# A change to a kernel

A Trainium2 kernel in Tile. Each change is traced through the code before it is run; then its result is given, and at the end why.

## The inputs

From the reference program:

~~~python
kernel_name = 'mk_conv_preact_d2_conv_nchw32_4fd965'
def setup_inputs(seed: int = 0):
    np.random.seed(seed)
    _w = jnp.asarray
    def _rec_inputs():
        import jax
        import jax.numpy as jnp
        _gk = jax.random.key(seed)
        x = -0.00033 + 1 * jax.random.normal(jax.random.fold_in(_gk, 1), (8, 32, 252, 252), jnp.float32)
        return x
    x = _rec_inputs()
    def _L0_conv_setup():
        import jax, jax.numpy as jnp
        import numpy as np
        key = jax.random.key(seed)
        k1, k2 = jax.random.split(key)
        x = jax.random.normal(k1, (8, 32, 252, 252), dtype=jnp.float32)
        weight = jax.random.normal(k2, (32, 32, 5, 5), dtype=jnp.float32)
        return {'x': x, 'weight': weight}
    _L0_conv_all = _L0_conv_setup()
    _L0_conv_in = {k: v for k, v in _L0_conv_all.items() if k in ('weight', )}
    del _L0_conv_all
    def _L1_conv_setup():
        import jax, jax.numpy as jnp
        import numpy as np
        key = jax.random.key(seed)
        k1, k2 = jax.random.split(key)
        x = jax.random.normal(k1, (8, 32, 252, 252), dtype=jnp.float32)
        weight = jax.random.normal(k2, (32, 32, 5, 5), dtype=jnp.float32)
        return {'x': x, 'weight': weight}
    _L1_conv_all = _L1_conv_setup()
    _L1_conv_in = {k: v for k, v in _L1_conv_all.items() if k in ('weight', )}
    del _L1_conv_all
    return {
        "x": x,
        "L0_conv_weight": _L0_conv_in["weight"],
        "L1_conv_weight": _L1_conv_in["weight"],
    }
~~~

## The kernel

This version passes the check below. Parts that the changes do not touch are left out, as marked.

~~~python
from contextlib import ExitStack
import concourse.bass as bass
import concourse.tile as tile
from concourse import mybir
from concourse.masks import make_identity
from concourse._compat import with_exitstack
F32 = mybir.dt.float32
BF16 = mybir.dt.bfloat16
AF = mybir.ActivationFunctionType
ALU = mybir.AluOpType
AX = mybir.AxisListType
E = mybir.EngineType
P = 128
Q = 32
EPS = 1e-5
SLOT = 15.3
@with_exitstack
def tile_conv_preact_x2(ctx: ExitStack, tc: tile.TileContext, x: bass.AP, w0: bass.AP, w1: bass.AP, out: bass.AP):
    nc = tc.nc
    B, C, H, W = x.shape
    K = w0.shape[1]
    assert (C, K, H, W) == (32, 5, 252, 252)
    NB = H // 2
    NT = 4
    ROWS = 4 * NT
    NCH = 8
    WIN = (NB + 2, NB + 3)
    WOUT = (NB, NB + 1)
    WMAX = WIN[1]
    NPIX = NB * NB
    PIECE = 1134
    NPIECE = NPIX // PIECE
    NU = 6 * 3 * P
    const = ctx.enter_context(tc.tile_pool(name="const", bufs=1))
    xpool = ctx.enter_context(tc.tile_pool(name="xpool", bufs=2))
    spool = ctx.enter_context(tc.tile_pool(name="spool", bufs=2))
    ypool = ctx.enter_context(tc.tile_pool(name="ypool", bufs=9))
    tpool = ctx.enter_context(tc.tile_pool(name="tpool", bufs=2))
    vpool = ctx.enter_context(tc.tile_pool(name="vpool", bufs=1))
    cpool = ctx.enter_context(tc.tile_pool(name="cpool", bufs=1))
    wpool = ctx.enter_context(tc.tile_pool(name="wpool", bufs=3))
    opool = ctx.enter_context(tc.tile_pool(name="opool", bufs=2))
    small = ctx.enter_context(tc.tile_pool(name="small", bufs=2))
    dram = ctx.enter_context(tc.tile_pool(name="dram", bufs=1, space=bass.MemoryType.DRAM))
    psum = ctx.enter_context(tc.tile_pool(name="psum", bufs=1, space=bass.MemoryType.PSUM))
    V, A, G, T, S = nc.vector, nc.scalar, nc.gpsimd, nc.tensor, nc.sync
    stt = V.scalar_tensor_tensor
    table = []
    def at(t: float, fn, *args, **kw):
        table.append((t, len(table), fn, args, kw))
    m24 = [psum.tile([P, 512], F32, tag=f"m{k}", name=f"m{k}") for k in (2, 4)]
    pairs13 = [psum.tile([P, 512], F32, tag=f"pairs{k}", name=f"pairs{k}") for k in (1, 3)]
    sums05 = psum.tile([P, 2, 512], F32, tag="sums05", name="sums05")
    extra = psum.tile([P, 2, 512], F32, tag="extra", name="extra")
    def open_sums():
        for bank in [t[:, e] for e in range(2) for t in (sums05, extra)] + pairs13:
            for q in range(4):
                T.matmul(bank[:, q * P : (q + 1) * P], ident, ident, start=(q == 0), stop=True, skip_group_check=True)
    def quad(cp: int, rp: int) -> slice:
        q = 2 * cp + rp
        return slice(q * Q, (q + 1) * Q)
    quads = [(cp, rp) for cp in range(2) for rp in range(2)]
    halves = [slice(0, 64), slice(64, 128)]
    def runs(rows):
        got = []
        for i, r in enumerate(rows):
            if got and r == got[-1][1] + 2 * got[-1][2]:
                got[-1][2] += 1
            else:
                got.append([i, r, 1])
        return got
    def image_row(r: int) -> int:
        if r < 0:
            return -r if r == -1 else 0
        return {252: 250, 253: 249, 254: 2, 255: 3, 256: 3}.get(r, r)
    xs, xtail = {}, {}
    def load(b: int, c: int, lo: int, n: int):
        if lo == ROWS:
            xtail[b] = small.tile([P, 2, 256], F32, tag="xtail", bufs=1, name=f"xtail_{b}")
        elif lo == 0:
            xs[b, c] = xpool.tile([P, ROWS, 256], F32, tag="xs", name=f"xs_{b}_{c}")
        t = xtail[b] if lo == ROWS else xs[b, c][:, lo : lo + n]
        q0 = c * ROWS + lo
        for cp, rp in quads[: 2 if once(b, c) else 4]:
            rows = [image_row(2 * (q0 + i) - 3 + rp) for i in range(n)]
            for i, r, m in runs(rows):
                S.dma_start(t[quad(cp, rp), i : i + m, 1 - cp : 1 - cp + W], x[b, :, r : r + 2 * m - 1 : 2, :])
    def borders(b: int, c: int, lo: int, n: int):
        t = xtail[b] if lo == ROWS else xs[b, c][:, lo : lo + n]
        G.tensor_copy(t[0:64, :, 0:255:254], t[0:64, :, 2:251:248])
        if once(b, c):
            G.tensor_copy(t[0:64, :, 253:254], t[0:64, :, 251:252])
            G.tensor_copy(t[0:64, :, 255:256], t[0:64, :, 3:4])
        else:
            G.tensor_copy(t[64:128, :, 252:253], t[64:128, :, 250:251])
            G.tensor_copy(t[64:128, :, 254:255], t[64:128, :, 2:3])
    def even_columns(b: int, c: int, lo: int, n: int):
        t = xs[b, c][:, lo : lo + n]
        copy = V.tensor_copy if (b, c, lo) == (0, 2, 2) else A.copy
        copy(t[64:128, :, 0:256:2], t[0:64, :, 1:256:2])
    def once(b: int, c: int) -> bool:
        return c != NCH - 1 and (c != 1 if b > 1 else c != 3 if b else True)
    def copied_late(b: int, c: int) -> bool:
        return once(b, c) and (b > 1 or (b == 1 and c > 3))
    def parts(b: int, c: int):
        if once(b, c):
            return ((0, 10), (10, 6)) if (b, c) == (0, 0) else ((0, 2), (2, 14))
        return ((0, ROWS),) + (((ROWS, 2),) if c == NCH - 1 else ())
    ident = const.tile([P, P], F32, tag="ident", name="ident")
    member = const.tile([P, C // 2], F32, tag="member", name="member")
    member2 = const.tile([P, C // 2], F32, tag="member2", name="member2")
    avg = {}
    coef = const.tile([P, 2], F32, tag="coef", name="coef")
    eye = const.tile([P, Q], F32, tag="eye", name="eye")
    resid = const.tile([P, 6, Q], F32, tag="resid", name="resid")
    def matrices():
        avg_yy = const.tile([P, 4, C // 2, 2], F32, tag="avg_yy", name="avg_yy")
        avg_sy = const.tile([P, 4, C // 2, 2], F32, tag="avg_sy", name="avg_sy")
        avg_ss = const.tile([P, C // 2, 8], F32, tag="avg_ss", name="avg_ss")
# ... lines 120 to 131 left out
        avg["ss"] = avg_ss.rearrange("p g j -> p (g j)")
        for i, v in enumerate((1.0, 6.0)):
            V.memset(coef[:, i : i + 1], v)
    GR = ((0.25, -1 / 6, -1 / 6, 1 / 24, 1 / 24, 0.0), (0.0, -1 / 6, 1 / 6, 1 / 12, -1 / 12, 0.0))
    def residual():
        gr = const.tile([P, 6], F32, tag="gr", name="gr")
        for cp, rp in quads:
            for k in range(6):
                G.memset(gr[quad(cp, rp), k : k + 1], GR[1 - rp][k])
        V.tensor_reduce(eye, ident.rearrange("p (q o) -> p o q", o=Q), axis=AX.X, op=ALU.add)
        for k in range(6):
            V.tensor_scalar(resid[:, k, :], eye, gr[:, k : k + 1], None, ALU.mult)
    stats, norm = {}, {}
    def begin_sums(b: int, l: int):
        n = (NPIECE, 3 * NCH)[l]
        stats[b, l] = (
            small.tile([P, 2 + l, n], F32, tag=f"acc{l}", name=f"acc_{b}_{l}"),
            small.tile([P, 1], F32, tag=f"negk{l}", name=f"negk_{b}_{l}"),
        )
        if l == 1:
            G.memset(stats[b, l][0], 0.0)
    def first_sum(b: int, l: int, i: int, n: int, src, junk, reduce: bool = False):
        if i == 0:
            begin_sums(b, l)
        acc, negk = stats[b, l]
        if reduce:
            V.tensor_reduce(acc[:, 0, i : i + 1], src, axis=AX.X, op=ALU.add)
        else:
            A.activation(junk, src, AF.Identity, accum_out=acc[:, 0, i : i + 1])
        if i == 0:
            A.activation(negk, acc[:, 0, 0:1], AF.Copy, scale=-1.0 / n)
    def second_sum(b: int, l: int, i: int, src, junk):
        acc, negk = stats[b, l]
        A.activation(junk, src, AF.Square, bias=negk, accum_out=acc[:, 1, i : i + 1])
    pieces = {}
    def load_piece(b: int, i: int):
        src = x[b].rearrange("ch h w -> (ch h w)").rearrange("(p n) -> p n", p=P)
        if b == 0:
            t = ypool.tile([P, PIECE], F32, tag="y", name=f"st_{b}_{i}")
        else:
            t = spool.tile([P, PIECE], F32, tag="st", name=f"st_{b}_{i}")
        parts = 3 if (b, i) == (0, NPIECE - 1) else 1
        m = PIECE // parts
        for j in range(parts):
            S.dma_start(t[:, j * m : (j + 1) * m], src[:, i * PIECE + j * m : i * PIECE + (j + 1) * m])
        pieces[b, i] = t
    def piece_sums(b: int, i: int, reduce: bool = False):
        t = pieces.pop((b, i))
        first_sum(b, 0, i, PIECE, t, t, reduce)
        second_sum(b, 0, i, t, t)
    SUMMED = (0, 3, 6, 8, 11)
    OTHERS = tuple(i for i in range(NPIECE) if i not in SUMMED)
    bn = vpool.tile([P, 3 * len(OTHERS), 6], F32, tag="sdiff", name="bn")
    bn_sums = const.tile([P, 6], F32, tag="bn_sums", name="bn_sums")
    def first_sums(i: int):
        t = pieces[0, i]
        if i in SUMMED:
            j = SUMMED.index(i)
            junk = vpool.tile([P, PIECE], BF16, tag="t13", name=f"junk_0_{i}")
            first_sum(0, 0, j, PIECE, t, junk)
            second_sum(0, 0, j, t, junk)
        else:
            j, n = OTHERS.index(i), PIECE // 3
            for k in range(3):
                V.bn_stats(bn[:, 3 * j + k, :], t[:, k * n : (k + 1) * n])
    def summed_moments():
        n, f = len(SUMMED) * PIECE, len(SUMMED) / NPIECE
        acc, negk = stats[0, 0]
        tot = tiny("tot", 0, 0, 3)[:, 0:2]
# ... lines 201 to 209 left out
    def other_moments():
        V.bn_aggr(bn_sums[:, 3:5], bn)
    def first_mean():
        f = len(OTHERS) / NPIECE
        mva, nvara = chain[0, 0]
        ba = bn_sums[:, 3:5]
        diff = bn_sums[:, 5:6]
        V.tensor_sub(diff, ba[:, 0:1], mva[:, 0:1])
        mv = tiny("mv", 0, 0, 2)
        stt(mv[:, 0:1], diff, f, mva[:, 0:1], ALU.mult, ALU.add)
        chain[0, 0] = [mv, nvara, diff, ba]
    def first_variance():
        f = len(OTHERS) / NPIECE
        mv, nvara, diff, ba, pm = chain[0, 0]
        sq = tiny("sq", 0, 0)
        stt(sq, diff, -f * (1 - f), diff, ALU.mult, ALU.mult)
        nvar = tiny("nvar", 0, 0)
        stt(nvar, ba[:, 1:2], -f, nvara, ALU.mult, ALU.add)
        V.tensor_add(nvar, nvar, sq)
        chain[0, 0] = [mv, nvar, pm]
    def root_table():
        t = tiny("std", 0, 0)
        A.activation(t, coef[:, 0:1], AF.Sqrt)
    def tiny(name: str, b: int, l: int, n: int = 1):
        return small.tile([P, n], F32, tag=name, name=f"{name}_{b}_{l}")
# ... lines 235 to 248 left out
    def group_mean(b: int, l: int):
        mv = chain[b, l][0]
        pm = m24[0][:, 509:511]
        T.matmul(pm[:, 0:1], avg[("ss", "yy")[l]], mv[:, 0:1], start=True, stop=True)
        if l == 0:
            T.matmul(pm[:, 1:2], avg["sy"], mv[:, 0:1], start=True, stop=True)
        chain[b, l].append(pm)
# ... lines 256 to 268 left out
    def group_var(b: int, l: int):
        pv = m24[0][:, 511:512]
        T.matmul(pv, avg[("sy", "yy")[l]], chain[b, l][0], start=True, stop=True)
        chain[b, l] = [pv]
    def variance(b: int, l: int):
        var = tiny("var", b, l)
        V.tensor_scalar(var, chain[b, l][0], EPS, None, ALU.add)
        std = tiny("std", b, l)
        A.activation(std, var, AF.Sqrt)
        chain[b, l] = [var, std]
    def inverse(b: int, l: int):
        var, std = chain.pop((b, l))
        inv = tiny("inv", b, l)
        V.reciprocal(inv, std)
        fix = tiny("fix", b, l)
        V.tensor_mul(fix, inv, inv)
        V.tensor_mul(fix, fix, var)
        V.tensor_scalar(fix, fix, -0.5, 1.5, ALU.mult, ALU.add)
        rstd = tiny(f"rstd{l}", b, l)
        V.tensor_mul(rstd, inv, fix)
        norm[b, l][0] = rstd
    def finish_stats(b: int, l: int, *times):
        for t, fn in zip(times, (moments, group_mean, deviations, group_var, variance, inverse)):
            at(t, fn, b, l)
    udram, uraw, wraw, scaled = {}, {}, {}, {}
    def load_weights(l: int, eng):
        t = ypool.tile([P, K, K, C], F32, tag="y", name=f"wraw{l}")
        for q in range(4):
            eng.dma_start(t[q * Q : (q + 1) * Q], (w0, w1)[l])
        wraw[l] = t
# ... lines 299 to 311 left out
    def first_blocks():
        blocks = wraw["b"] = ypool.tile([P, 3, 3, P], F32, tag="y", name="blocks0")
        G.memset(blocks, 0.0)
        for _ in fill_blocks(0, blocks, G):
            pass
    def first_transform():
        blocks = wraw["b"]
        u = uraw[0] = wpool.tile([P, 6, 3, P], F32, tag="u", name="uraw0")
# ... lines 320 to 322 left out
        t = cpool.tile([P, 2, 3, P], F32, tag="sd", name="g_sums")
# ... lines 324 to 331 left out
    def transform_weights(l: int, v):
        blocks = ypool.tile([P, 3, 3, P], F32, tag="y", name=f"blocks{l}")
        v.memset(blocks, 0.0)
        yield from fill_blocks(l, blocks, v)
        u = wpool.tile([P, 6, 3, P], F32, tag="u", name=f"uraw{l}")
# ... lines 337 to 352 left out
        ):
            fn(*args)
            yield
        uraw[l] = u
        while True:
            yield
    def keep_weights(l: int):
        d = dram.tile([P, NU], F32, tag=f"ud{l}", name=f"ud{l}")
        A.dma_start(d, uraw[l].rearrange("p k c q -> p (k c q)"))
        udram[l] = d
    def fetch_weights(b: int, l: int):
        u = wpool.tile([P, 6, 3, P], F32, tag="u", name=f"u_{b}_{l}")
        S.dma_start(u.rearrange("p k c q -> p (k c q)"), udram[l])
        scaled[b, l] = u
    def add_residual(eng, u, ks):
        for cp, rp in quads:
            to = (2 * (1 - cp) + (1 - rp)) * Q
            dst = u[quad(cp, rp), ks, 1 + cp, to : to + Q]
            eng.tensor_add(dst, dst, resid[quad(cp, rp), ks])
    wc = [const.tile([P, 2, 2, P], F32, tag=f"wc{l}", name=f"wc{l}") for l in range(2)]
    def halve_middle(b: int, l: int):
        A.activation(wc[l][:, 1], scaled[b, l][:, 0:6:5, 1], AF.Copy, scale=0.5)
    def column_weights(b: int, l: int):
        g, w = scaled[b, l][:, 0:6:5], wc[l]
        V.tensor_add(w[:, 0], g[:, :, 0], g[:, :, 2])
        stt(w[:, 1], w[:, 0], 0.5, w[:, 1], ALU.mult, ALU.add)
        V.tensor_sub(w[:, 0], w[:, 0], g[:, :, 1])
    def scale_weights(b: int, l: int):
        flat = scaled[b, l].rearrange("p k c q -> p (k c q)")
        A.activation(flat, flat, AF.Copy, scale=norm[b, l][0])
    def residual_blocks():
        t = ypool.tile([P, 2, 3, P], F32, tag="y", name="resid24")
        resid24.append(t)
        G.memset(t, 0.0)
        for cp, rp in quads:
            to = (2 * (1 - cp) + (1 - rp)) * Q
            G.tensor_copy(t[quad(cp, rp), :, 1 + cp, to : to + Q], resid[quad(cp, rp), 2:5:2])
    resid24 = []
    pairs = (slice(2, 5, 2), slice(1, 4, 2), slice(0, 6, 5))
    def scale_points(b: int, l: int, ks: slice):
        u, f = scaled[b, l], "p k c q -> p k (c q)"
        A.activation(u[:, ks].rearrange(f), u[:, ks].rearrange(f), AF.Copy, scale=norm[b, l][0])
    def first_weights(ks: slice):
        if (0, 0) not in scaled:
            scaled[0, 0] = wpool.tile([P, 6, 3, P], F32, tag="u", name="u_0_0")
        u, f = scaled[0, 0], "p k c q -> p k (c q)"
        A.activation(u[:, ks].rearrange(f), uraw[0][:, ks].rearrange(f), AF.Copy, scale=norm[0, 0][0])
    def first_point(k: int):
        if (0, 0) not in scaled:
            scaled[0, 0] = wpool.tile([P, 6, 3, P], F32, tag="u", name="u_0_0")
        stt(scaled[0, 0][:, k], uraw[0][:, k], norm[0, 0][0], resid24[0][:, k // 2 - 1], ALU.mult, ALU.add)
    def evens_odds(l: int):
        return (WOUT[l] + 1) // 2, WOUT[l] // 2
    ts = {}
    fixed = []
    ytile, ytail = {}, {}
    def transform(t0: float, t1: float, b: int, l: int, c: int, free: float = -100.0, now=(0, 0, 0)):
        wi = WIN[l]
        got = {}
        sent = l == 1 and (b, c) != (0, 0)
        def source():
            if l == 0:
                nxt = xs[b, c + 1] if c + 1 < NCH else xtail[b]
                return xs[b, c][:, :, 0:256:2], nxt[:, :, 0:256:2]
            return ytile[b, c], ytile[b, c + 1] if c + 1 < NCH else ytail[b]
        def row_sums(add: bool):
            t, nxt = source()
            if not add:
                i = max(order.index((b, l, c)) - order.index((B - 2, 1, NCH - 2)), 0)
                got["v"] = vpool.tile([P, ROWS, wi], F32, tag=("va", "v")[i % 2], name=f"v_{b}_{l}_{c}")
                got["vt"] = got["v"].rearrange("p (t i) w -> p t i w", i=4)
                G.dma_start(got["v"], t)
            else:
                G.dma_start(got["v"][:, 0 : ROWS - 2], t[:, 2:ROWS], accum_op=ALU.add)
                G.dma_start(got["v"][:, ROWS - 2 : ROWS], nxt[:, 0:2], accum_op=ALU.add)
        def row_pairs(j0: int = 0, j1: int = NT):
            if j0 == 0:
                got["v"] = vpool.tile([P, ROWS, wi], F32, tag="v", name=f"v_{b}_{l}_{c}")
            v, (t, nxt) = got["v"], source()
            r0, r1 = 4 * j0, min(4 * j1, ROWS - 2)
            (V.tensor_add if l else V.tensor_sub)(v[:, r0:r1], t[:, r0 + 2 : r1 + 2], t[:, r0:r1])
            got["vt"] = v.rearrange("p (t i) w -> p t i w", i=4)
        def row_quads(j0: int = 0, j1: int = NT):
            if j0 == 0:
                got["u"] = vpool.tile([P, 2, NT, wi], F32, tag="u12", name=f"u12_{b}_{l}_{c}")
            u1, u2, (t, nxt) = got["u"][:, 0], got["u"][:, 1], source()
            r0, k1 = 4 * j0, min(j1, NT - 1)
            f = 4.0 if l else -4.0
            stt(u1[:, j0:j1], t[:, r0 + 1 : 4 * j1 : 4], f, t[:, r0 + 3 : 4 * j1 : 4], ALU.mult, ALU.add)
            stt(u2[:, j0:k1], t[:, r0 + 2 : 4 * k1 : 4], f, t[:, r0 + 4 : 4 * k1 + 1 : 4], ALU.mult, ALU.add)
        def last_rows():
            u2, (t, nxt) = got["u"][:, 1], source()
            if not sent:
                (V.tensor_add if l else V.tensor_sub)(got["v"][:, ROWS - 2 : ROWS], nxt[:, 0:2], t[:, ROWS - 2 : ROWS])
            stt(u2[:, NT - 1], t[:, ROWS - 2], 4.0 if l else -4.0, nxt[:, 0], ALU.mult, ALU.add)
        def point2(j0: int = 0, j1: int = NT):
            if j0 == 0:
                t = tpool.tile([P, 2, NT, wi], F32, tag="t24", bufs=1, name=f"t24_{b}_{l}_{c}")
                if not fixed:
                    fixed.append(vpool.tile([P, 2, NT, WMAX], F32, tag="t13", name="t13"))
                ts[b, l, c] = {0: t, 1: fixed[0][:, :, :, 0:wi]}
            V.tensor_sub(ts[b, l, c][0][:, 0, j0:j1], got["u"][:, 1, j0:j1], got["u"][:, 0, j0:j1])
        def point4(j0: int = 0, j1: int = NT):
            vt = got["vt"][:, j0:j1]
            stt(ts[b, l, c][0][:, 1, j0:j1], vt[:, :, 1], -2.0, vt[:, :, 2], ALU.mult, ALU.add)
        def point3():
            stt(ts[b, l, c][1][:, 1], got["vt"][:, :, 1], 2.0, got["vt"][:, :, 2], ALU.mult, ALU.add)
        def point1():
            stt(ts[b, l, c][1][:, 0], got["u"][:, 1], norm[b, l][1][:, 1:2], got["u"][:, 0], ALU.add, ALU.add)
        def points05():
            if by_columns(b, l, c):
                t = vpool.tile([P, NT, 2, wi], F32, tag="u12", name=f"t05_{b}_{l}_{c}")
            else:
                t = tpool.tile([P, NT, 2, wi], F32, tag="t05", name=f"t05_{b}_{l}_{c}")
            stt(t, got["vt"][:, :, 0:2], 4.0 if l else -4.0, got["vt"][:, :, 2:4], ALU.mult, ALU.add)
            ts[b, l, c][2] = t
        def columns():
            t, (m, mo) = ts[b, l, c][2], evens_odds(l)
            sd = vpool.tile([P, 2, NT, 2, m], F32, tag="sdiff", name=f"sdiff_{b}_{l}_{c}")
            d = tpool.tile([P, NT, 2, 2, m], F32, tag="t05", name=f"d05_{b}_{l}_{c}")
# ... lines 473 to 484 left out
            ts[b, l, c][2] = d, sd
        if (b, l, c) == order[0]:
            at(t0 - 33.3, row_quads, 0, 2)
            at(t0 - 31, point2, 0, 2)
            for fn in (row_pairs, point4):
                at(t0, fn, 0, 2)
            at(t0 + 0.2, row_quads, 2, 4)
            at(t0 + 0.2, row_pairs, 2, 4)
            at(t0 + 0.2, last_rows)
            at(t0 + 0.2, point2, 2, 4)
            at(t0 + 0.2, point4, 2, 4)
            at(t0 + 4.9, point1)
            at(t0 + 5.5, point3)
            at(t0 + 6.2, points05)
        else:
            if sent:
                two = begin(order.index((b, l, c)) - 2)
                at(two + 1.45, row_sums, False)
                at(two + 8.4, row_sums, True)
            else:
                at(t0, row_pairs)
            for dt, fn in ((2, row_quads), (3.2, last_rows), (3.6, point2)):
                at(t0 + dt, fn)
            at(max(t0 + 4.2, free + 9.45) if sent else t0 + 4.2, point4)
            at(max(t0 + 5.5, free + 7.8), point1)
            at(max(t0 + 5.6, free + (11.1 if by_columns(*now) else 10.25)), point3)
            at(t1, points05)
            if by_columns(b, l, c):
                at(t1 + 1.5, columns)
    def conv(b: int, l: int, c: int, t0: float, t1: float, t2: float = 0.0, j0: int = 0, j1: int = NT, m05=None, later: float = 10.2):
        wo = WOUT[l]
        nt = j1 - j0
        n = nt * wo
        f = nt / NT
        first = (b, l, c) == order[0]
        columns = by_columns(b, l, c)
        (ne, no), both = evens_odds(l), slice(0, 2)
        got = {}
        def tiles(k: int):
            return (1 if (l, c, k) == (0, 0, 0) else 0), (nt - 1 if (c, j1, k) == (NCH - 1, NT, 5) else nt)
        def product(k: int, i: int, i0: int = 0, i1: int = nt):
            i0, i1 = max(i0, tiles(k)[0]), min(i1, tiles(k)[1])
            which, e = {2: (0, 0), 4: (0, 1), 1: (1, 0), 3: (1, 1), 0: (2, 0), 5: (2, 1)}[k]
            add = which == 1 or (which == 2 and m05 is None)
            ps = m24[e] if which == 0 else pairs13[e] if which == 1 else m05[e] if m05 else sums05[:, e]
            u, t = scaled[b, l], ts[b, l, c][which]
            rhs = t[:, :, e] if which == 2 else t[:, e]
            dst = ps[:, 0:n].rearrange("p (t w) -> p t w", t=nt)[:, i0:i1]
            T.matmul(
                dst, u[:, k, 2 - i, :], rhs[:, j0 + i0 : j0 + i1, i : i + wo],
                start=(i == 0 and not add), stop=(i == 2), skip_group_check=add,
            )
        def half(tile_, i: int, e: slice, m: int):
            return tile_[:, e, i * nt * ne : (i + 1) * nt * ne].rearrange("p e (t w) -> p e t w", t=nt)[:, :, :, 0:m]
        def middle(i: int):
            return extra[:, 2 - i, 0 : 2 * nt * ne].rearrange("p (e t w) -> p e t w", e=2, t=nt)
        def column_product(i: int, e: int):
            (d, sd), one = ts[b, l, c][2], slice(e, e + 1)
            if i in (1, 2):
                dst, w, rhs = middle(3 - i)[:, one], wc[l][:, 2 - i, e], sd[:, i - 1, :, e]
            else:
                m = no if i else ne
                dst, w, rhs = half(sums05, i // 3, one, m), scaled[b, l][:, 5 * e, 2 - 2 * (i // 3)], d[:, :, e, i // 3, 0:m]
            use = slice(*tiles(5 * e))
            T.matmul(dst[:, 0, use], w, rhs[:, use], start=(i == 2), stop=True, skip_group_check=(i != 2))
        def seed_columns():
            A.activation(middle(2), middle(1), AF.Copy, scale=0.5)
        def rows(a):
            return a.rearrange("p (t w) -> p t w", t=nt)
        def yrow(i: int):
            cols = slice(1, 1 + wo) if l == 0 else slice(0, wo)
            return got["y"][:, i : 4 * nt : 4, cols]
        def total(i: int):
            part, n = (2 if i in (1, 2) else 0), 2 * c + i // 2
            return {"accum_out": stats[b, 1][0][:, part, n : n + 1]} if l == 0 else {}
        def seed(e: int):
            src, dst = m24[e][:, 0:n], pairs13[e][:, 0:n]
            if e == 0:
                A.activation(dst, src, AF.Identity, bias=norm[b, l][1][:, 0:1])
            else:
                A.copy(dst, src)
        def evacuate(e: int):
            if e == 0:
                got["sd"] = cpool.tile([P, 3, n], F32, tag="sd", name=f"sd_{b}_{l}_{c}_{j0}")
            A.copy(got["sd"][:, 1 + e], m24[e][:, 0:n])
        def open_rest():
            T.matmul(extra[:, 0, n:512], ident, ident[:, 0 : 512 - n], start=False, stop=True, skip_group_check=True)
        def first_pair():
            A.copy(got["sd"][:, 0], pairs13[0][:, 0:n])
        def difference(e: int):
            d = got["sd"][:, 1 + e]
            stt(d, d, -2.0, pairs13[e][:, 0:n], ALU.mult, ALU.add)
        def inner():
            sd, s1 = got["sd"], rows(pairs13[1][:, 0:n])
            s0, d0, d1 = (rows(sd[:, i]) for i in range(3))
            got["y"] = ypool.tile([P, 4 * nt, (WMAX, wo)[l]], F32, tag="y", name=f"y_{b}_{l}_{c}_{j0}")
            if l == 0:
                ytile[b, c] = got["y"]
            f, op = (1.0, ALU.add) if l else (-1.0, ALU.subtract)
            stt(yrow(2), s1, 4.0 * f, s0, ALU.mult, op, **total(2))
            stt(yrow(1), d1, 2.0 * f, d0, ALU.mult, op, **total(1))
        def parts05():
            sd, s1 = got["sd"], pairs13[1][:, 0:n]
            to = (sd[:, 0], sd[:, 1]) if m05 or columns else [sums05[:, e, 0:n] for e in range(2)]
            V.tensor_add(to[0], s1, sd[:, 0])
            stt(to[1], sd[:, 2], 8.0, sd[:, 1], ALU.mult, ALU.add)
        def outer_out(e: int, engines):
            if e == 0:
                got["outer"] = out_tile(b, c, "outer")
            t = slice(*tiles(5 * e))
            for cp, eng in enumerate(engines):
                to, bank = got["outer"][halves[e]], sums05[halves[cp], e]
                if columns:
                    dst = to.rearrange("p t (j i a) -> p t i j a", i=2, a=2)[:, t, :, :, cp]
                    src = bank[:, 0 : 2 * nt * ne].rearrange("p (i t j) -> p t i j", i=2, t=nt)[:, t]
                else:
                    dst, src = to[:, t, cp : 2 * wo : 2], rows(bank[:, 0:n])[:, t]
                (eng.copy if eng is A else eng.tensor_copy)(dst, src)
        def outer(e: int):
            t = slice(*tiles(5 * e))
            dst = yrow(3 * e)[:, t]
            if m05:
                stt(dst, rows(m05[e][:, 0:n])[:, t], 0.0, rows(got["sd"][:, e])[:, t], ALU.add, ALU.add, **total(3 * e))
            else:
                A.activation(dst, rows(sums05[:, e, 0:n])[:, t], AF.Copy, **total(3 * e))
        def outer_columns(i: int):
            y = got["y"].rearrange("p (t r) w -> p r t w", r=4)[:, 0:4:3, :, (1 - l) + i : (1 - l) + wo : 2]
            src = half(sums05, i, both, no if i else ne)
            if (l, c) == (0, 0):
                for e in range(2):
                    t = slice(*tiles(5 * e))
                    to = total(3 * i) if e else {"accum_out": stats[b, 1][0][:, 0, 2 * NCH + i : 2 * NCH + i + 1]}
                    A.activation(y[:, e, t], src[:, e, t], AF.Copy, scale=1.0 - 2 * i, **to)
            else:
                A.activation(y, src, AF.Copy, scale=1.0 - 2 * i, **total(3 * i))
        def column_parts():
            m12, m2 = middle(2), middle(1)
            sd = got["sd"][:, 0:2].rearrange("p e (t w) -> p e t w", t=nt)
            even, odd = sd[:, :, :, 0::2], sd[:, :, :, 1::2]
            V.tensor_add(half(sums05, 0, both, ne), m12, even)
            if l:
                V.tensor_sub(odd, odd, m2[:, :, :, 0:no])
                V.tensor_add(half(sums05, 1, both, no), odd, m12[:, :, :, 0:no])
            else:
                V.tensor_sub(odd, m2[:, :, :, 0:no], odd)
                V.tensor_sub(half(sums05, 1, both, no), odd, m12[:, :, :, 0:no])
        step = 2.55 * f
        te = t0 + 6 * step if nt == NT else t1
        for i, k in enumerate((2, 4, 1, 3)):
            for h in range(3):
                if first and i < 2:
                    for j in (0, 2):
                        at(t0 + 1.3 * i + step * j / 2 + 0.1 * h, product, k, h, j, j + 2)
                else:
                    at(t0 + step * (i + h / 3) + (0.85 if columns and i == 3 and h else 0.0), product, k, h)
        for i, k in enumerate(() if columns else (0, 5)):
            for h in range(3):
                at((te - 2 * step if m05 else t1 + later) + step * (i + h / 3), product, k, h)
        for e in range(2):
            t = t0 + (5.1 * f if e else 3.9 if first else 2.6 * f)
# ... lines 645 to 650 left out
        if columns:
            for i in range(4):
                at(t0 + (11.05 if i % 2 else 8.5) + 0.2 * i, column_product, 2 - i % 2, i // 2)
                at(t1 + later + 0.4 * i, column_product, 3 * (i % 2), i // 2)
            at(t0 + 9.3, seed_columns)
            at(t0 + 12.9, parts05)
            at(t1 + 1.5, column_parts)
            for i in range(2):
                if l == 0:
# ... lines 660 to 662 left out
        elif m05:
            at(t0 + 12.9 * f, parts05)
            if c == NCH - 1 if l == 0 else nt == NT:
                at(te - 0.01, open_rest)
            at(te, outer, 0)
            at(te, outer, 1)
        else:
            at(t1 + 1.5, parts05)
            for e in range(2):
                if l == 0:
                    at(t2 + 0.05, outer, e)
                else:
                    at(t2 + 0.05, outer_out, e, (V, V) if e and (b, c) == (B - 1, NCH - 2) else (A, A))
        if nt < NT:
            store_half(t1, b, c, j0 // 2, got)
        elif l == 0:
            keep(te if m05 else t1, None if m05 else t2, b, c, got)
        else:
            store(t1, t1 + 1.5 if m05 else t2 + 0.7, b, c, got, m05 is not None)
    def keep(t1: float, t2, b: int, c: int, got):
        def shift():
            acc, negk = stats[b, 1]
            A.activation(negk, acc[:, 2, 0:1], AF.Copy, scale=1.0 / (NT * NB))
        def squares(i: int, j: slice, e: slice):
            acc, negk = stats[b, 1]
            src = got["y"].rearrange("p (j e) w -> p j e w", e=4)[:, j, e, 1 : 1 + NB]
            pool, tag = (spool, "st") if c == NCH - 1 else (vpool, "sdiff")
            junk = pool.tile([P, 2 * NT * NB], BF16, tag=tag, name=f"junk_{b}_{c}_{i}")
            n = (j.stop - j.start) * len(range(4)[e])
            dst = junk[:, 0 : n * NB].rearrange("p (j e w) -> p j e w", e=len(range(4)[e]), w=NB)
            at_ = 3 * c + i
            A.activation(dst, src, AF.Square, bias=negk, scale=1.0 if i else -1.0, accum_out=acc[:, 1, at_ : at_ + 1])
        def reflect():
            lo, hi = (1 if c == 0 else 0), (ROWS - 1 if c == NCH - 1 else ROWS)
            y, copy, r = got["y"], A.copy, slice(lo, hi)
            def negated(dst, src):
                A.activation(dst, src, AF.Copy, scale=-1.0)
            copy(y[:, r, 0:1], y[:, r, 1:2])
            copy(y[0:64, r, NB + 1 : NB + 2], y[0:64, r, NB : NB + 1])
            copy(y[64:128, r, NB + 1 : NB + 2], y[64:128, r, NB - 1 : NB])
            copy(y[:, r, NB + 2 : NB + 3], y[:, r, 2:3])
            if c == 0:
                negated(y[:, 0, :], y[:, 1, :])
                t = ytail[b] = small.tile([P, 2, WMAX], F32, tag="ytail", name=f"ytail_{b}")
                negated(t, y[:, 2:4, :])
            if c == NCH - 1:
                for cp in range(2):
                    negated(y[quad(cp, 0), ROWS - 1, :], y[quad(cp, 0), ROWS - 2, :])
                    negated(y[quad(cp, 1), ROWS - 1, :], y[quad(cp, 1), ROWS - 3, :])
        if c == 0:
            at(t1 + (0.4 if t2 is None else 2.0), shift)
        last = c == NCH - 1
        if t2 is None:
            times = (t1 - 1.9, t1 + 1.6, t1 + 25) if last else (t1 + 0.5, t1 + 13.4, t1 + 6.6)
        else:
            ends = [begin(order.index((b, 0, c)) + n) - 0.2 for n in (2, 3)]
            times = min(t1 + 13.5, ends[0]), t2 + 0.7 if b == B - 1 and c == NCH - 2 else min(t2 + 12.2, ends[1]), t2 + 7.8
        if (b, c) == (0, 0):
            times = t1 + 5.9, *times[1:]
        at(times[0], squares, 0, slice(0, NT), slice(1, 3))
        if 0 < c and not last:
            at(times[1], squares, 1, slice(0, NT), slice(0, 4, 3))
        else:
            at(times[1], squares, 1, slice(1 if c == 0 else 0, NT), slice(0, 1))
            at(times[1], squares, 2, slice(0, NT if c == 0 else NT - 1), slice(3, 4))
        at(times[2], reflect)
    def send_rows(b: int, c: int, h: int, s: int, got, engines):
        o = got["o"]
        for rp in range(2):
            r = 2 * (c * ROWS + 8 * h + 4 * s) - 1 + rp
            use = [i for i in range(4) if 0 <= r + 2 * i < H]
            if not use:
                continue
            i, m = use[0], len(use)
            q = 2 * s + rp
            engines[rp].dma_start(
                out[b, :, r + 2 * i : r + 2 * i + 2 * m - 1 : 2, :], o[q * Q : (q + 1) * Q, i : i + m, 1 : 1 + W]
            )
    def last_but_one(b: int, c: int) -> bool:
        return (b, c) == (B - 1, NCH - 2)
    def out_tile(b: int, c: int, name: str):
        pool, tag = (spool, "st") if last_but_one(b, c) else (opool, "o")
        return pool.tile([P, NT, 2 * WOUT[1] + 2], F32, tag=tag, name=f"o_{name}_{b}_{c}")
    def store(t1: float, t0: float, b: int, c: int, got, from_y: bool):
        end = last_but_one(b, c)
        def interleave(name: str, k: int):
            if k == 0:
                got[name] = out_tile(b, c, name)
            i = 3 * k if name == "outer" else 1 + k
            n = NT - 1 if (c, i) == (NCH - 1, 3) else NT
            copy = V.tensor_copy if end else A.copy
            for cp in range(2):
                copy(got[name][halves[k], 0:n, cp : 2 * WOUT[1] : 2], got["y"][halves[cp], i : 4 * n : 4, :])
        def send(name: str):
            for k in range(2):
                for rp in range(2):
                    r = 2 * (c * ROWS + (3 * k if name == "outer" else 1 + k)) - 1 + rp
                    use = [j for j in range(NT) if 0 <= r + 8 * j < H]
                    j, m, q = use[0], len(use), 2 * k + rp
                    (G if end else S).dma_start(
                        out[b, :, r + 8 * j : r + 8 * (j + m - 1) + 1 : 8, :],
                        got[name][q * Q : (q + 1) * Q, j : j + m, 1 : 1 + W],
                    )
        if from_y:
            for k, t in enumerate((0, 3.3)):
                at(t0 + t, interleave, "outer", k)
        for k, t in enumerate((t1 + 7.0, t1 + 7.2) if end else (t0 + 5.8, t0 + 7.8) if from_y else (t0 + 3.3, t0 + 5.8)):
            at(t, interleave, "inner", k)
        at(t0 + (4.6 if from_y else 2.6), send, "outer")
        at(t1 + 7.3 if end else t0 + 9.1, send, "inner")
    def store_half(t0: float, b: int, c: int, h: int, got):
        def interleave(s: int, rows: slice, engines):
            if (s, rows.start) == (0, 1):
                got["o"] = opool.tile([P, 4, 2 * WOUT[1] + 2], F32, tag="o", name=f"o_{b}_{c}_{h}")
            for cp in range(2):
                dst, src = got["o"][halves[s], rows, cp : 2 * WOUT[1] : 2], got["y"][halves[cp], 4 * s : 4 * s + 4][:, rows]
                eng = engines[cp]
                (eng.copy if eng is A else eng.tensor_copy)(dst, src)
        for s in range(2):
            eng = (A, A) if h or not s else (V, V)
            at(t0 - 0.2, interleave, s, slice(1, 3), eng)
            at(t0 + 1.4, interleave, s, slice(0, 1) if h and s else slice(0, 4, 3), (A, V) if h else eng)
            at(t0 + 1.4, send_rows, b, c, h, s, got, (S, A) if h and s else (S, S))
    order = [(0, 0, c) for c in range(NCH)]
    for k in range((B - 1) * NCH):
        order += [(1 + k // NCH, 0, k % NCH), (k // NCH, 1, k % NCH)]
    order += [(B - 1, 1, c) for c in range(NCH)]
    for n in ((0, 1, 0), (B - 2, 1, NCH - 2)):
        i = order.index(n)
        order[i : i + 2] = order[i + 1], n
    inputs = [(b, c) for b in range(B) for c in range(NCH)]
    at_once = {order.index(n) for n in [(0, 0, c) for c in range(NCH)] + [(b, 0, NCH - 1) for b in range(B)] + [(0, 1, 0), (B - 2, 1, NCH - 3)]}
    def by_columns(b: int, l: int, c: int) -> bool:
        if l == 0:
            return c < NCH - 1 and (b > 1 or (b == 1 and c > 1))
        return c in {B - 1: (1, 2, 3, 4, 5), B - 2: (1, 2, 3)}.get(b, (1, 2, 3, 5, 7))
    own = [5.1 if i in at_once else 1.7 if by_columns(*n) else 0.0 for i, n in enumerate(order)]
    late = [0.0 if i in at_once else 1.7 if by_columns(*n) else 5.1 for i, n in enumerate(order)]
    def begin(i: int) -> float:
        return sum(10.2 + (own + [0.0])[j] + (late[j - 1] if j else 0.0) for j in range(i))
    t0 = -100.0
# ... lines 804 to 807 left out
    for i in range(7):
        at(t0, load_piece, 0, i)
    at(t0 + 4, first_blocks)
    for i in range(NPIECE):
        at(t0 + 5 + 1.5 * i, first_sums, i)
        if i + 7 < NPIECE:
            at(t0 + 5.1 + 1.5 * i, load_piece, 0, i + 7)
    at(t0 + 14, first_transform)
    at(t0 + 18, residual)
    head = [(inputs[i], part) for i in range(3) for part in parts(*inputs[i])]
    for i, (n, part) in enumerate(head):
        at(t0 + 26 + i / 10, load, *n, *part)
        at(t0 + (29.5, 60, 60, 70, 70.1, 75)[i], borders, *n, *part)
        at(t0 + (30.2, 62, 62.1, 71, 100 + 6.2, 100 + 10.2)[i], even_columns, *n, *part)
        if i == 3:
            at(t0 + 26 + i / 10, load_weights, 1, S)
    def warm(n: int, src):
        for _ in range(n):
            T.matmul(m24[1][:, 0:P], ident, src[:, 0:P], start=True, stop=True)
    at(t0 + 25, open_sums)
    at(t0 + 26, lambda: warm(14, pieces[0, 12]))
# ... lines 829 to 838 left out
    at(t0 + 33.5, inverse, 0, 0)
    transform(t0 + 64, 0.0, *order[0])
    at(t0 + 19, residual_blocks)
    at(t0 + 63.7, first_point, 2)
    at(t0 + 63.9, first_point, 4)
    for i, ks in enumerate(pairs[1:]):
        at(t0 + 65 + i / 10, first_weights, ks)
        at(t0 + 68.95 + i / 10, lambda ks=ks: add_residual(V, scaled[0, 0], ks))
# ... lines 847 to 849 left out
    for i in range(32):
        at(begin(i // 5) + 8.0, next, steps)
    at(begin(8), keep_weights, 1)
    for i, (b, l, c) in enumerate(order):
        t0, t1, t2 = (begin(i + j) for j in range(3))
        if i in at_once:
            conv(b, l, c, t0, t1, m05=(extra[:, 0], extra[:, 1]))
        elif i + 1 == len(order):
            conv(b, l, c, t0, t0 + 12.75, 0.0, 0, 2, m05=(extra[:, 0], extra[:, 1]))
            conv(b, l, c, t0 + 12.75, t0 + 20.4, 0.0, 2, 4, m05=(sums05[:, 0], sums05[:, 1]))
        elif i + 2 == len(order):
            conv(b, l, c, t0, t1, t1 + 10.3, later=5.1)
        else:
            conv(b, l, c, t0, t1, t2, later=10.2 + own[i + 1])
        if i + 1 < len(order):
            transform(t0 + (6.3 if i == 0 else 2.9), t1 + 0.2, *order[i + 1], free=t0, now=(b, l, c))
            nb, nl, ncx = order[i + 1]
            k = inputs.index((nb, ncx)) + 2
            if nl == 0 and 2 < k < len(inputs):
                kb, kc = inputs[k]
                for part in parts(kb, kc):
                    if copied_late(kb, kc):
                        at(t0 + 9.5, load, kb, kc, *part)
                        at(begin(i + 2) + 4.0 if part[0] else t1 + 5.5, borders, kb, kc, *part)
                        at(begin(i + 3) + 4.0 if part[0] else t1 + 9.35, even_columns, kb, kc, *part)
                        continue
                    early = once(*inputs[k]) or nb == 0
                    at(t0 + (14.0 if nb == 0 and part[0] == ROWS else 4.0 if early else 9.5), load, *inputs[k], *part)
                    at(t1 + (0.2 if early else 9.0), borders, *inputs[k], *part)
                    if once(kb, kc):
                        t = 5.25 if part[0] == 0 and (kb, kc) != (1, 0) else (20.0 if kc == 2 else 13.55) if kb else 8.5
                        at(t1 + t, even_columns, kb, kc, *part)
        if c == 0 and any(by_columns(b, l, k) for k in range(NCH)):
            t = begin(i - 1) if l == 0 and b > 1 else t2 if l == 0 else t0
            at(t + 5.4, halve_middle, b, l)
            at(t + 8.2, column_weights, b, l)
        if b and l == 0 and c == 0:
            at(t0 + 0.1, begin_sums, b, 1)
        if l == 0 and b + 1 < B:
            wide = 1 if b == 0 else 2
            if c == 0:
                for j in range(2):
                    at(begin(i - 1) + 1.0 if b > 1 else t0 + (8.0 if b else 1.0), load_piece, b + 1, j)
            if c < NPIECE // 2:
                for j in range(2):
                    p = 2 * c + j
                    t = (t1 if wide == 2 and j else t0) + (8.6 + 2.5 * j if wide == 1 else 9.8)
                    if b == 1 and p < 4:
                        t = begin(NCH + (1, 1, 2, 2)[p]) + (9.8, 12.4, 9.8, 15.5)[p]
                    at(t, piece_sums, b + 1, p)
                    if p + 2 < NPIECE:
                        at(t + 2.6, load_piece, b + 1, p + 2)
            if c == 2:
                at(t0 + 14, fetch_weights, b + 1, 0)
            if c == NCH - 1:
                finish_stats(b + 1, 0, *(t0 + t for t in (1.55, 4.4, 4.5, 6.9 if b else 7.7, 7.8, 8.4)))
                for j, ks in enumerate(pairs):
                    at(t0 + (9.5, 10.4, 11.3)[j], scale_points, b + 1, 0, ks)
                    at(t0 + (10.4, 12.3, 14)[j], lambda b=b, ks=ks: add_residual(G, scaled[b + 1, 0], ks))
        if l == 0 and c == NCH - 1:
            te = t0 + 15.3
            at(te + 0.1, fetch_weights, b, 1)
            finish_stats(b, 1, *(te + t for t in (3.0 if b < B - 1 else 4.4, 6.85, 6.86, 10.25 if b else 9.9, *((12.82, 13.55) if b < B - 1 else (11.3, 12.5)))))
            for j, ks in enumerate(pairs):
                at(te + (14.5, 15.5, 21)[j], scale_points, b, 1, ks)
                at(te + (15.5, 17.5, 22)[j], lambda b=b, ks=ks: add_residual(G, scaled[b, 1], ks))
    with tc.manual_schedule(engines={E.PE, E.DVE, E.Activation, E.Pool, E.SP}):
        for _, _, fn, args, kw in sorted(table, key=lambda e: e[:2]):
            fn(*args, **kw)
_OUTS = [((8, 32, 252, 252), "float32")]
def kernel(**inputs):
# ... lines 921 to 932 left out
    for name, a in laid.items():
        arrays[f"in_{name}_dram"] = a
        args.append(nc.dram_tensor(f"in_{name}_dram", a.shape, _mybir.dt.from_np(a.dtype), kind="ExternalInput").ap())
    for i, (shape, dtype) in enumerate(_OUTS):
        dt = _mybir.dt.from_np(_np.dtype(dtype))
        args.append(nc.dram_tensor(f"out_{i}_dram", shape, dt, kind="ExternalOutput").ap())
    with _tile.TileContext(nc) as tc:
        tile_conv_preact_x2(tc, *args)
    r = _run(nc, [arrays], core_ids=[0])
    got = tuple(r.results[0][f"out_{i}_dram"] for i in range(len(_OUTS)))
    return got[0]
~~~

## The check

Each version is built for the chip and then run in the instruction-level simulator with its race detector on. The run must end, and the outputs must be finite and agree with the reference within bounds. A version can fail by a data race, a semaphore race, a deadlock, NaN or inf, wrong values, a read of memory that it has not written, or a refusal by the build. The simulator fills memory that was never written with NaN and refuses most reads of bytes that still belong to an earlier tile. Tile gives a tile its slot at its first write; tiles of one tag take their slots in the order in which the code first writes them, while other ready work may be reordered; a deadlock over slots is found when the kernel is built.

## Change 1, to the kernel above

~~~diff
--- before.py
+++ after.py
@@ -33,7 +33,7 @@
     NU = 6 * 3 * P
     const = ctx.enter_context(tc.tile_pool(name="const", bufs=1))
     xpool = ctx.enter_context(tc.tile_pool(name="xpool", bufs=2))
-    spool = ctx.enter_context(tc.tile_pool(name="spool", bufs=2))
+    spool = ctx.enter_context(tc.tile_pool(name="spool", bufs=1))
     ypool = ctx.enter_context(tc.tile_pool(name="ypool", bufs=9))
     tpool = ctx.enter_context(tc.tile_pool(name="tpool", bufs=2))
     vpool = ctx.enter_context(tc.tile_pool(name="vpool", bufs=1))
@@ -169,7 +169,8 @@
         if b == 0:
             t = ypool.tile([P, PIECE], F32, tag="y", name=f"st_{b}_{i}")
         else:
-            t = spool.tile([P, PIECE], F32, tag="st", name=f"st_{b}_{i}")
+            pool, tag = (vpool, "va") if b == 1 and i % 2 else (spool, "st")
+            t = pool.tile([P, PIECE], F32, tag=tag, name=f"st_{b}_{i}")
         parts = 3 if (b, i) == (0, NPIECE - 1) else 1
         m = PIECE // parts
         for j in range(parts):
@@ -410,6 +411,7 @@
         wi = WIN[l]
         got = {}
         sent = l == 1 and (b, c) != (0, 0)
+        sent_u = sent and order[order.index((b, l, c)) - 1][1] == 0
         def source():
             if l == 0:
                 nxt = xs[b, c + 1] if c + 1 < NCH else xtail[b]
@@ -425,6 +427,16 @@
             else:
                 G.dma_start(got["v"][:, 0 : ROWS - 2], t[:, 2:ROWS], accum_op=ALU.add)
                 G.dma_start(got["v"][:, ROWS - 2 : ROWS], nxt[:, 0:2], accum_op=ALU.add)
+        def four_times():
+            got["u"] = vpool.tile([P, 2, NT, wi], F32, tag="ua", name=f"ua_{b}_{l}_{c}")
+            src = source()[0].rearrange("p (t i) w -> p i t w", i=4)
+            A.activation(got["u"], src[:, 1:3], AF.Copy, scale=4.0)
+        def outer_rows():
+            t, nxt = source()
+            u1, u2 = got["u"][:, 0], got["u"][:, 1]
+            G.dma_start(u1, t[:, 3:ROWS:4], accum_op=ALU.add)
+            G.dma_start(u2[:, 0 : NT - 1], t[:, 4:ROWS:4], accum_op=ALU.add)
+            G.dma_start(u2[:, NT - 1], nxt[:, 0], accum_op=ALU.add)
         def row_pairs(j0: int = 0, j1: int = NT):
             if j0 == 0:
                 got["v"] = vpool.tile([P, ROWS, wi], F32, tag="v", name=f"v_{b}_{l}_{c}")
@@ -501,10 +513,15 @@
                 two = begin(order.index((b, l, c)) - 2)
                 at(two + 1.45, row_sums, False)
                 at(two + 8.4, row_sums, True)
+                if sent_u:
+                    at(two + 5.3, four_times)
+                    at(two + 8.5, outer_rows)
             else:
                 at(t0, row_pairs)
-            for dt, fn in ((2, row_quads), (3.2, last_rows), (3.6, point2)):
-                at(t0 + dt, fn)
+            for dt, fn in ((2, row_quads), (3.2, last_rows)):
+                if not sent_u:
+                    at(t0 + dt, fn)
+            at(t0 + 3.6, point2)
             at(max(t0 + 4.2, free + 9.45) if sent else t0 + 4.2, point4)
             at(max(t0 + 5.5, free + 7.8), point1)
             at(max(t0 + 5.6, free + (11.1 if by_columns(*now) else 10.25)), point3)
@@ -694,7 +711,7 @@
             A.activation(dst, src, AF.Square, bias=negk, scale=1.0 if i else -1.0, accum_out=acc[:, 1, at_ : at_ + 1])
         def reflect():
             lo, hi = (1 if c == 0 else 0), (ROWS - 1 if c == NCH - 1 else ROWS)
-            y, copy, r = got["y"], A.copy, slice(lo, hi)
+            y, copy, r = got["y"], A.copy if c in (0, NCH - 1) else G.tensor_copy, slice(lo, hi)
             def negated(dst, src):
                 A.activation(dst, src, AF.Copy, scale=-1.0)
             copy(y[:, r, 0:1], y[:, r, 1:2])
@@ -741,7 +758,7 @@
     def last_but_one(b: int, c: int) -> bool:
         return (b, c) == (B - 1, NCH - 2)
     def out_tile(b: int, c: int, name: str):
-        pool, tag = (spool, "st") if last_but_one(b, c) else (opool, "o")
+        pool, tag = (xpool, "xs") if last_but_one(b, c) else (opool, "o")
         return pool.tile([P, NT, 2 * WOUT[1] + 2], F32, tag=tag, name=f"o_{name}_{b}_{c}")
     def store(t1: float, t0: float, b: int, c: int, got, from_y: bool):
         end = last_but_one(b, c)
@@ -766,7 +783,7 @@
         if from_y:
             for k, t in enumerate((0, 3.3)):
                 at(t0 + t, interleave, "outer", k)
-        for k, t in enumerate((t1 + 7.0, t1 + 7.2) if end else (t0 + 5.8, t0 + 7.8) if from_y else (t0 + 3.3, t0 + 5.8)):
+        for k, t in enumerate((t1 + 7.0, t1 + 7.2) if end else (t0 + 5.8, t0 + 7.8) if from_y else (t1 + 8.0, t0 + 3.3)):
             at(t, interleave, "inner", k)
         at(t0 + (4.6 if from_y else 2.6), send, "outer")
         at(t1 + 7.3 if end else t0 + 9.1, send, "inner")
@@ -888,8 +905,8 @@
         if l == 0 and b + 1 < B:
             wide = 1 if b == 0 else 2
             if c == 0:
-                for j in range(2):
-                    at(begin(i - 1) + 1.0 if b > 1 else t0 + (8.0 if b else 1.0), load_piece, b + 1, j)
+                for j in range(1 if b else 2):
+                    at(begin(i - 1) + 4.0 if b > 1 else t0 + (8.0 if b else 1.0), load_piece, b + 1, j)
             if c < NPIECE // 2:
                 for j in range(2):
                     p = 2 * c + j
@@ -897,8 +914,9 @@
                     if b == 1 and p < 4:
                         t = begin(NCH + (1, 1, 2, 2)[p]) + (9.8, 12.4, 9.8, 15.5)[p]
                     at(t, piece_sums, b + 1, p)
-                    if p + 2 < NPIECE:
-                        at(t + 2.6, load_piece, b + 1, p + 2)
+                    ahead = 1 if b else 2
+                    if p + ahead < NPIECE:
+                        at(t + 2.6, load_piece, b + 1, p + ahead)
             if c == 2:
                 at(t0 + 14, fetch_weights, b + 1, 0)
             if c == NCH - 1:
~~~

### Trace

1. Hunks in order.
- `spool` goes from `bufs=2` to `bufs=1`.
- `load_piece`: odd pieces of image 1 move to `vpool` tag `va`.
- `transform`: a flag `sent_u`.
- New `four_times` (ScalarE writes tag `ua`, `[P,2,4,129]`) and `outer_rows` (three accumulating Pool DMAs into it).
- Schedule: with `sent_u`, `row_quads` and `last_rows` are dropped and `point2` stays.
- `reflect`: chunks 1 to 6 copy on `G`.
- `out_tile`: chunk (7,6) moves from `st` to `xs`.
- `store`: inner interleaves move to `t1 + 8.0` and `t0 + 3.3`.
- Prefetch: depth 1 for `b >= 1`, and the start moves from 1.0 to 4.0 for `b > 1`.

2. Space. `st` holds at most 1134*4 = 4536 B, and one buffer goes. `ua` adds 2*4*129*4 = 4128 B. `va` is already 16*129*4 = 8256 B, so a 4536 B piece fits. An output tile of 4*254*4 = 4064 B fits in the 16384 B `xs` slot. SBUF use falls by about 408 B.

3. Image 1 pieces. Chunk 0 loads pieces 0 and 1 at +1.0, into `st` and `va`. Sums 0 come at 8.6, load 2 at 11.2, sums 1 at 11.1, load 3 at 13.7: each slot's reader precedes its next writer. The last odd piece, 13, is summed at `begin(6)+11.1`. The first `row_sums` user of `va` is (0,1,1), index 11, at `begin(9)+1.45`. No overlap.

4. Depth 1 for image 2. `piece_sums(2,0)` is at `begin(9)+9.8`, so `load_piece(2,1)` is at that value plus 2.6, while `piece_sums(2,1)` is at `begin(9)+12.4`. Nominally these tie; can rounding put the pop first and raise a KeyError? begin(9) is eight terms of 10.2+5.1 and one of 10.2. In units of 2^-49 it rounds to 74647163823665968, with a spacing of 16. Adding 9.8 rounds to 80164073367194832, and adding 2.6 rounds to 81627743246090240. Adding 12.4 directly gives 81627743246090237, which also rounds to ...240. The keys are equal, and `len(table)` puts the load first, as it was registered in the p=0 trip. Closed by `key=lambda e: e[:2]`.

5. Later pieces. (2,2) loads at `begin(9)+15.0` and is summed at `begin(10)+9.8`. (2,3) loads at `begin(10)+12.4`, summed at 15.5. For `wide == 2` in the middle, sums come at t0+9.8 and t1+9.8, each load 2.6 after the preceding sum. The last sum, c=6, is at `begin(i+1)+9.8`.

6. Junk in the single `st`. Chunk 7's `squares` run at t1-1.9 and t1+1.6 with t1 = te = t0+15.3, so the last is at +16.9. For b=1, (1,0,7) is index 22 and (2,0,0) is index 24: image 3's piece 0 loads at `begin(23)+4`, where begin(23) is at least begin(22)+15.3. That is +19.3 or later, after the junk; the old +1.0 could have gone before it. For image 2 the load is at `begin(8)+8`, and chunk (0,7)'s last junk is at begin(8)+1.6. No cycle over the slot.

7. Arithmetic of `u`. The rearranged `src[:, 1:3]` gives rows 4j+1 and 4j+2, times 4. The adds are `t[:, 3:ROWS:4]` (4 rows), `t[:, 4:ROWS:4]` (3 rows: 4, 8, 12) and `nxt[:, 0]` for j=3. These equal `row_quads` and `last_rows` with f=4. `last_rows` touched `v` only `if not sent`, so nothing else is lost. Widths are 129 on both sides (`WMAX`, `wi`). The ACTIVATE has three free dimensions and SBUF operands.

8. Who orders the accumulates? The Trainium skill, in its DMA page, warns that an accumulate beside another access of the same bytes loses data unless the earlier completion is awaited. The three destinations are disjoint. The ScalarE write, DMA and VectorE `point2` all go through one tracked tile, so Tile adds the waits. Issue from `G` is what that page demands for accumulate.

9. `ua` lifetime. Index 13 (0,1,2) is the first user, as index 11 follows (0,1,0) and keeps `row_quads`. Allocation is at `begin(i-2)+5.3`. The preceding user's last read, `point1`, is at `begin(i-3)+8.4`, at least 7.1 earlier. `point2` at `begin(i-1)+6.5` follows `outer_rows` at `begin(i-2)+8.5`. Near the end, (6,1,6) follows (7,0,7), still two or more places after (6,1,5). (6,1,7) and image 7 keep `row_quads`.

10. Source rows. `four_times` reads the `ytile` that `row_sums(False)` reads 3.85 earlier; `outer_rows` reads `nxt` just after `row_sums(True)` does. Both y reads end before the removed reads would, so `ypool` slots free no later.

11. `reflect` on Pool. Operands are SBUF, with start partitions 0 and 64. No copy reads a column that another of them writes, so the skill's warning on Q7 cores crossing partitions does not bite. Its inputs are written earlier in program order, and the tracked tile supplies waits to later Pool DMAs. Chunks 0 and 7, with `negated`, stay on ScalarE.

12. Output slots. Could the early inner allocation lock `opool`? For consecutive layer-1 chunks, the next inner tile is written at `begin(i+2)+8.0`. Outer was sent at +3.3; inner goes at +9.8. One of two slots is free. The next outer, at `begin(i+3)+0.05`, comes after +9.8 because chunks are at least 10.2 apart. The final chunk's first half tile, at +12.55, also comes after.

13. `got["y"]` at t1+8.0: the call time of `inner` is in conv lines left out. Printed (7,1,6) already reads the same rows at t1+7.0, and k=0 still precedes k=1 (t2+4.0). The (7,1,6) tiles in `xs` come after layer 0's last reads.

14. Forecast: no fault was followed to an end. The riskiest new access is the accumulate into `ua`, closed by the tracked `got["u"]` tile and its allocation after the old `point1`. Residual risk lies in slot order and the unseen `inner` time. A pass is expected.

Verdict before the run: it passes the check (chance of passing: 85 in 100).

### Result

The version passed the check. It also gave the right result on a Trainium2 chip.

## Why change 1 passed

A near version deadlocked:

~~~text
DeadlockException: Deadlock detected!
Tile ua_7_1_2_10753 (needed by I-10754, InstActivation from kernel.py::432) is waiting for a slot of tag 'ua' of pool 'vpool' (bufs=1); all of that tag's slots are held by ua_7_1_1_10675.
If the tiles on a line above must be live at the same time, raise bufs= for their tag or give some of them another tag.
  line 955, in kernel: with _tile.TileContext(nc) as tc:
~~~

From that version to this one:

~~~diff
--- before.py
+++ after.py
@@ -412,4 +412,5 @@
         got = {}
         sent = l == 1 and (b, c) != (0, 0)
+        sent_u = sent and order[order.index((b, l, c)) - 1][1] == 0
         def source():
             if l == 0:
@@ -513,10 +514,11 @@
                 at(two + 1.45, row_sums, False)
                 at(two + 8.4, row_sums, True)
-                at(two + 5.3, four_times)
-                at(two + 8.5, outer_rows)
+                if sent_u:
+                    at(two + 5.3, four_times)
+                    at(two + 8.5, outer_rows)
             else:
                 at(t0, row_pairs)
             for dt, fn in ((2, row_quads), (3.2, last_rows)):
-                if not sent:
+                if not sent_u:
                     at(t0 + dt, fn)
             at(t0 + 3.6, point2)
~~~

The easiest break was the single `ua` slot. `four_times` sits on ScalarE at `begin(order.index((b, l, c)) - 2)` plus 5.3, while the previous chunk's `point1`, the last reader of `u`, sits one `begin` before its own chunk, plus 8.4.

In the near version every sent chunk used `ua`. For (7,1,2) both times count from `begin` of (7,1,0): the write at +5.3 waits for `point1` of (7,1,1) at +8.4. A wait alone need not lock. Here, likely, `halve_middle` at +5.4 stands behind the blocked activation on ScalarE, and `column_weights` at +8.2 needs it and stands before `point1` on VectorE. That closes a cycle. The message names the tile pair, not these two calls.

`sent_u = sent and order[order.index((b, l, c)) - 1][1] == 0` keeps `ua` for chunks whose predecessor is layer 0. Users are then at least two places apart, so the old `point1` comes at least 7.1 before the new write. The other sent chunks take `row_quads` with tag `u12`.

The rule comes from the code's order and the stated first-write slot rule; the message confirms the blocked slot.

The trace in hindsight. The forecast was right. Step 9 decided it: index 13 as first user, the 7.1 gap and the fallback for (6,1,7) and image 7 all recount correctly. It did not look at `halve_middle`, which likely makes adjacency fatal.

Step 2 gives the output tile a wrong size: `2 * WOUT[1] + 2` is 256, so the tile holds 4*256*4 = 4096 B, not 4064 B. It still fits in the `xs` slot, so the conclusion stands.

Step 6 is false in "the old +1.0 could have gone before it": `late` of the preceding chunk, (0,1,6) at index 21, is 5.1, so `begin(23)` is `begin(22)+20.4` and the old load was at +21.4, after the junk at +16.9.

Step 13 rested on the left-out time of `inner`. The pass settles that doubt and the slot order in the build; the chip result was right too.

To carry over. When a tile with one slot is first written ahead of its chunk, compare that write with the previous user's last read for every adjacent pair in `order`, tail included. Where the write comes first, look for work queued behind it that the releasing engine needs.
